# A fifth place in the hi/lo split ring for passes 1 to 4, held in the pass-0 `hj_hi`/`hj_lo` buffers

A Trainium2 kernel in raw Bass, reviewed for correctness before it was run.

## The reference

~~~python
import numpy as np
import jax
import jax.numpy as jnp
def _softmax(x, axis=-1):
    return jax.nn.softmax(x, axis=axis)
def _gelu(x):
    return jax.nn.gelu(x, approximate=True)
def _silu(x):
    return jax.nn.silu(x)
def _sigmoid(x):
    return jax.nn.sigmoid(x)
def _layernorm(x, axis=-1, eps=1e-05):
    m = jnp.mean(x, axis=axis, keepdims=True)
    v = jnp.var(x, axis=axis, keepdims=True)
    return (x - m) / jnp.sqrt(v + eps)
def _scatter_add(tgt, idx, src, axis=0):
    return tgt.at[idx].add(src)
def _segment_sum(src, seg, n):
    return jax.ops.segment_sum(src, seg, n)
kernel_name = 'mk_adj_preln_d4_adj_r2_e48ccd'
def setup_inputs(seed: int=0):
    np.random.seed(seed)
    _w = jnp.asarray
    def _rec_inputs():
        import jax
        import jax.numpy as jnp
        _gk = jax.random.key(seed)
        x = -0.0005207 + 1.001 * jax.random.normal(jax.random.fold_in(_gk, 1), (4096, 128), jnp.float32)
        _a = jax.random.bernoulli(jax.random.fold_in(_gk, 2), 0.000976562, (4096, 4096))
        _a = jnp.logical_or(_a, jnp.swapaxes(_a, -1, -2))
        _a = jnp.logical_or(_a, jnp.eye(4096, dtype=bool))
        _af = _a.astype(jnp.float32)
        _af = _af * jax.random.uniform(jax.random.fold_in(_gk, 3), (4096, 4096), jnp.float32, 0.05, 1)
        adj = _af
        return (x, adj)
    x, adj = _rec_inputs()
    def _L0_gnn_setup():
        import jax, jax.numpy as jnp
        import numpy as np
        N = 8192
        IN_DIM = 128
        OUT_DIM = 128
        def _message(X, A, W):
            deg = jnp.sum(A, axis=1, keepdims=True)
            A_norm = A / jnp.where(deg > 0, deg, 1.0)
            return A_norm @ X @ W
        key = jax.random.key(seed)
        k1, k2, k3, k4 = jax.random.split(key, 4)
        X = jax.random.normal(k1, (N, IN_DIM), dtype=jnp.float32)
        A = jax.random.uniform(k2, (N, N), dtype=jnp.float32)
        W_in = jax.random.normal(k3, (IN_DIM, OUT_DIM), dtype=jnp.float32) / np.sqrt(IN_DIM)
        W_out = jax.random.normal(k4, (IN_DIM, OUT_DIM), dtype=jnp.float32) / np.sqrt(IN_DIM)
        return {'X': X, 'A': A, 'W_in': W_in, 'W_out': W_out}
    _L0_gnn_all = _L0_gnn_setup()
    _L0_gnn_in = {k: v for k, v in _L0_gnn_all.items() if k in ('W_in', 'W_out')}
    del _L0_gnn_all
    def _L1_gnn_setup():
        import jax, jax.numpy as jnp
        import numpy as np
        N, E, D = (4096, 4096, 128)
        key = jax.random.key(seed)
        k1, k2 = jax.random.split(key)
        X = jax.random.normal(k1, (N, D), dtype=jnp.float32)
        H = jax.random.uniform(k2, (N, E), dtype=jnp.float32)
        return {'X': X, 'H': H}
    _L1_gnn_all = _L1_gnn_setup()
    _L1_gnn_in = {k: v for k, v in _L1_gnn_all.items() if k in ()}
    del _L1_gnn_all
    def _L2_gnn_setup():
        import jax, jax.numpy as jnp
        import numpy as np
        N = 8192
        F_IN = 128
        F_OUT = 128
        key = jax.random.key(seed)
        k1, k2, k3 = jax.random.split(key, 3)
        x = jax.random.normal(k1, (N, F_IN), dtype=jnp.float32)
        adj = jax.random.uniform(k2, (N, N), dtype=jnp.float32)
        stdv = 1.0 / np.sqrt(F_OUT)
        w = jax.random.uniform(k3, (2 * F_IN, F_OUT), dtype=jnp.float32, minval=-stdv, maxval=stdv)
        return {'input': x, 'adj': adj, 'weight': w}
    _L2_gnn_all = _L2_gnn_setup()
    _L2_gnn_in = {k: v for k, v in _L2_gnn_all.items() if k in ('weight',)}
    del _L2_gnn_all
    def _L3_gnn_setup():
        import jax, jax.numpy as jnp
        import numpy as np
        N = 8192
        U = 128
        AVG_DEGREE = 32
        key = jax.random.key(seed)
        kx, ka, kw = jax.random.split(key, 3)
        x = jax.random.normal(kx, (N, U), dtype=jnp.float32)
        adj = (jax.random.uniform(ka, (N, N)) < AVG_DEGREE / N).astype(jnp.float32)
        W = jax.random.normal(kw, (U, U), dtype=jnp.float32) * 0.05
        b = jnp.zeros((U,), dtype=jnp.float32)
        return {'x': x, 'adj': adj, 'W': W, 'b': b}
    _L3_gnn_all = _L3_gnn_setup()
    _L3_gnn_in = {k: v for k, v in _L3_gnn_all.items() if k in ('W', 'b')}
    del _L3_gnn_all
    return {'x': x, 'adj': adj, 'L0_gnn_W_in': _L0_gnn_in['W_in'], 'L0_gnn_W_out': _L0_gnn_in['W_out'], 'L2_gnn_weight': _L2_gnn_in['weight'], 'L3_gnn_W': _L3_gnn_in['W'], 'L3_gnn_b': _L3_gnn_in['b']}
def reference(x, adj, L0_gnn_W_in, L0_gnn_W_out, L2_gnn_weight, L3_gnn_W, L3_gnn_b):
    import jax
    import jax.numpy as jnp
    def _L0_gnn_ref(X, A, W_in, W_out):
        import jax, jax.numpy as jnp
        import numpy as np
        N = 8192
        IN_DIM = 128
        OUT_DIM = 128
        def _message(X, A, W):
            deg = jnp.sum(A, axis=1, keepdims=True)
            A_norm = A / jnp.where(deg > 0, deg, 1.0)
            return A_norm @ X @ W
        X_in = _message(X, A, W_in)
        X_out = _message(X, A.T, W_out)
        return X_in + X_out
    def _L1_gnn_ref(X, H):
        import jax, jax.numpy as jnp
        import numpy as np
        N, E, D = (4096, 4096, 128)
        msg = jnp.matmul(H.T, X)
        inv_deg = 1.0 / H.sum(axis=0)
        inv_deg = jnp.where(jnp.isinf(inv_deg), 0.0, inv_deg)
        return msg * inv_deg[:, None]
    def _L2_gnn_ref(input, adj, weight):
        import jax, jax.numpy as jnp
        import numpy as np
        N = 8192
        F_IN = 128
        F_OUT = 128
        support = adj @ input
        h = jnp.concatenate([input, support], axis=1)
        return h @ weight
    def _L3_gnn_ref(x, adj, W, b):
        import jax, jax.numpy as jnp
        import numpy as np
        N = 8192
        U = 128
        AVG_DEGREE = 32
        adj = jax.lax.stop_gradient(adj)
        neigh1 = adj @ x
        x1 = jax.nn.swish(neigh1 @ W + b)
        neigh2 = adj @ x1
        x2 = jax.nn.swish(neigh2 @ W + b)
        return x2
    h = jnp.maximum(_layernorm(x, axis=-1), 0.0)
    x = x + _L0_gnn_ref(h, adj, L0_gnn_W_in, L0_gnn_W_out)
    h = jnp.maximum(_layernorm(x, axis=-1), 0.0)
    x = x + _L1_gnn_ref(h, adj)
    h = jnp.maximum(_layernorm(x, axis=-1), 0.0)
    x = x + _L2_gnn_ref(h, adj, L2_gnn_weight)
    h = jnp.maximum(_layernorm(x, axis=-1), 0.0)
    x = x + _L3_gnn_ref(h, adj, L3_gnn_W, L3_gnn_b)
    return x
_drawn_inputs = setup_inputs
def setup_inputs(seed=0):
    import zlib
    import numpy as np
    out = dict(_drawn_inputs(seed))
    spreads = {'L3_gnn_b': (0.0, 0.1)}
    factors = {}
    for name, (base, spread) in spreads.items():
        noise = np.random.default_rng([zlib.crc32(name.encode()), seed]).standard_normal(out[name].shape)
        drawn = base * np.exp(spread * noise) if base else spread * noise
        out[name] = jnp.asarray(drawn.astype(out[name].dtype))
    for name, factor in factors.items():
        out[name] = (out[name] * factor).astype(out[name].dtype)
    return out
~~~

## The kernel before

This version passed the check below.

Parts that the change does not touch are left out, as marked.

~~~python
from contextlib import ExitStack
import concourse.bass as bass
from concourse import mybir
P = 128
BANK = 512
F32 = mybir.dt.float32
F32R = mybir.dt.float32r
ALU = mybir.AluOpType
ACT = mybir.ActivationFunctionType
AX = mybir.AxisListType
FLT_MAX = 3.4028234663852886e38
EPS = 1e-5
def gnn_stack_kernel(nc, x_in, adj, w_in, w_out, w_l2, w_l3, b_l3, out):
    N, D = x_in.shape
    assert D == P and N == 4096
    T = N // P
    WIDE = 1024
    SL = N // WIDE
    TS = WIDE // P
    GT = BANK // P
    NG = T // GT
    SUP = N // BANK
    SLOTS = SUP * 4
    LAG = 2
    NRAW = 5
    RING0 = 4
    KEEP = 2
    PAIRS = (T - KEEP) // 2
# ... lines 29 to 31 left out
    adjT = nc.dram_tensor("adjT_scratch", [SL, T, P, WIDE], F32, kind="Internal").ap()
    adjT_v = adjT.rearrange("s t p c -> p s t c")
    ctx = ExitStack()
    with ctx:
        def sb(name, shape, dt=F32):
            return ctx.enter_context(nc.sbuf_tensor(name, shape, dt))
        def sem(name):
            return ctx.enter_context(nc.semaphore(name))
        raw = sb("raw", [P, NRAW, 2, WIDE])
        hi = sb("hi", [P, 4, WIDE], F32R)
        lo = sb("lo", [P, 4, WIDE], F32R)
        stage = sb("stage", [P, 4, 2, BANK])
        h_hi = sb("h_hi", [P, T * P], F32R)
        h_lo = sb("h_lo", [P, T * P], F32R)
        KEEP_AT = nc.sbuf_base
        g_hi = sb("g_hi", [P, T * P], F32R)
        g_lo = sb("g_lo", [P, T * P], F32R)
        hj_hi = sb("hj_hi", [P, WIDE], F32R)
        hj_lo = sb("hj_lo", [P, WIDE], F32R)
        keep = nc.alloc_sbuf_tensor_at("keep", [P, KEEP, N], F32, offset=KEEP_AT)
        acc = sb("acc", [P, N])
# ... lines 53 to 82 left out
        psP = ctx.enter_context(nc.psum_tensor("psP", [P, 2, BANK], F32))
        psT = ctx.enter_context(nc.psum_tensor("psT", [P, 2, BANK], F32))
        psQ = ctx.enter_context(nc.psum_tensor("psQ", [P, 2, BANK], F32))
        psE = ctx.enter_context(nc.psum_tensor("psE", [P, 2, BANK], F32))
# ... lines 87 to 114 left out
        c1_step = sem("c1_step")
        a_hi = sem("a_hi")
        a_lo = sem("a_lo")
        a_used = sem("a_used")
        p_half = sem("p_half")
        p_out = sem("p_out")
# ... lines 121 to 125 left out
        ln_rstd = sem("ln_rstd")
        half_ok = sem("half_ok")
        hn_ok = sem("hn_ok")
        pool_late = sem("pool_late")
        hs_hi = sem("hs_hi")
        hs_lo = sem("hs_lo")
        ht_done = sem("ht_done")
        ht_out = sem("ht_out")
        g_done = sem("g_done")
        g_out = sem("g_out")
        g_used = sem("g_used")
        part_out = sem("part_out")
        y_ok = sem("y_ok")
        o_ok = sem("o_ok")
        o_out = sem("o_out")
        def f32(ap):
            return ap.bitcast(F32)
        def cols(t, first, n):
            return t[:, bass.ds(first, n)]
        def base(p):
            return T * SL * (p - 1)
        RAW_PASS0 = [16 * SL * SUP // 2 if s < RING0 else 0 for s in range(NRAW)]
        RAW_CHUNK = PAIRS // NRAW * 16
        def slot(m):
            return (m + RING0) % NRAW
        def raw_count(kk):
            return RAW_PASS0[slot(kk)] + (kk // NRAW + 1) * 16
        def raw_visit(m):
            return SL * RAW_CHUNK + raw_count(m)
        def tile1(oc, k):
            if k < KEEP:
                return keep[:, k, bass.ds(oc * WIDE, WIDE)]
            return raw[:, slot((k - KEEP) // 2), k % 2, :]
        def tile2(n):
            return raw[:, slot(n // 2), n % 2, :]
        def nat_tile(r, first=0, n=WIDE):
            return raw[:, (r // 2) % RING0, r % 2, first:first + n]
        def nat_landed(J, r):
            return raw_in[(r // 2) % RING0], (J * SUP // 2 if isinstance(J, int) else J * (SUP // 2)) * 16 + (r // 8 + 1) * 16
        def t_dst(q):
            return stage[:, q % 4, :, :]
        def hn_view(g):
            return acc[:, g * BANK:(g + 1) * BANK]
        def hi_on_act(q, last):
            return q % 4 != 0 if last else q % 2 == 1
        ACT_HI = SLOTS // 2
        LN0, LN1, LN2, LN3 = 0, NG, 2 * NG, 3 * NG
        E0 = 2 * SL + NG
        VISITS = [
# ... lines 175 to 178 left out
        TILES = [(v, J * TS + j) for v, visit in enumerate(VISITS) for J in visit[2] for j in range(TS)]
        END = [sum(TS * len(visit[2]) for visit in VISITS[:v + 1]) for v in range(len(VISITS))]
        LAST2 = 3
        HOP2 = 8
        TAIL = 19
        BOTH = [v for v, visit in enumerate(VISITS) if visit[3]]
        PARTS = [v for v, (p, c, Js, both) in enumerate(VISITS) if len(Js) < SL]
# ... lines 186 to 189 left out
        NEVER = (-1000, -1000)
# ... lines 191 to 194 left out
        SOONER = dict(STEPS2, rows=(1, 2), add=(3, 4), stats=(4, 5), aggregate=(5, 7), norm=(7, 9),
# ... lines 196 to 202 left out
        def split_count(p, k):
# ... lines 204 to 206 left out
            return NG * p + 2 * made + k % TS // GT + 1
        def chunks_done(v):
            return 2 * SL + v + 1
        def e_index(v, i):
# ... lines 211 to 219 left out
        def _(sp):
            def load_super(J, I, guard):
                for half in range(2):
                    s = (2 * I + half) % RING0
                    if guard and half == 0:
                        sp.wait_ge(nat_used, J * SLOTS + I * 4 - 4)
                    sp.dma_start(raw[:, s, :, :],
                                 adj_t[:, 4 * I + 2 * half:4 * I + 2 * half + 2, bass.ds(J * WIDE, WIDE)]
                                 ).then_inc(raw_in[s], 16)
            def store_half(J, I, h):
# ... lines 230 to 233 left out
            def load_pair(oc, kk):
                sp.dma_start(raw[:, slot(kk), :, :], adj_t[:, KEEP + 2 * kk:KEEP + 2 * kk + 2, bass.ds(oc * WIDE, WIDE)]
                             ).then_inc(raw_in[slot(kk)], 16)
            def slab(J, first=False, last=False):
                for I in range(SUP):
                    if I + 1 < SUP:
                        load_super(J, I + 1, guard=not (first and I == 0))
                    elif not last:
                        load_super(J + 1, 0, guard=True)
                    if last and 1 <= I <= SL:
# ... lines 244 to 254 left out
            sp.dma_start(x[:, BANK:WIDE].rearrange("p (t d) -> p t d", d=P), x_t[:, GT:TS, :]).then_inc(x_loaded[1], 16)
            load_super(0, 0, guard=False)
            sp.dma_start(x[:, WIDE:2 * WIDE].rearrange("p (t d) -> p t d", d=P), x_t[:, TS:2 * TS, :]).then_inc(x_loaded[2], 16)
            sp.dma_start(x[:, 2 * WIDE:].rearrange("p (t d) -> p t d", d=P), x_t[:, 2 * TS:, :]).then_inc(x_loaded[3], 16)
# ... lines 259 to 264 left out
            slab(SL - 1, last=True)
            def load_chunk(oc, lead):
                for kk in range(PAIRS):
                    if lead and kk < 3:
                        continue
                    if lead and kk < NRAW:
                        if kk == 3:
                            sp.wait_ge(nat_used, SL * SLOTS)
                    elif kk >= NRAW:
                        sp.wait_ge(a_lo, oc * T + KEEP + 2 * (kk - NRAW) + 2)
                    else:
# ... lines 276 to 278 left out
            with sp.Fori(1, SL) as oc:
                load_chunk(oc, False)
            for h in range(2):
                sp.wait_ge(stored[h], 16 * SL * SUP)
            for m in range(len(TILES) // 2):
                if m >= NRAW:
                    sp.wait_ge(a_lo, base(2) + 2 * (m - NRAW) + 2)
                else:
                    sp.wait_ge(a_lo, base(2) - T + KEEP + 2 * (m + PAIRS - NRAW) + 2)
                v, k = TILES[2 * m]
                sp.dma_start(raw[:, slot(m), :, :], adjT_v[:, VISITS[v][1], k:k + 2, :]).then_inc(raw_in[slot(m)], 16)
        @block.gpsimd
        def _(pool):
            pool.memset(ident[:, :], 0.0).then_inc(ident_zero, 1)
            pool.wait_ge(ident_zero, 1)
            pool.affine_select(out=ident[:, :], in_=ident[:, :], compare_op=ALU.not_equal, fill=1.0,
                               base=0, pattern=[[-1, P]], channel_multiplier=1).then_inc(ident_ok, 1)
            pool.memset(minus_half[:, :], -0.5).then_inc(half_ok, 1)
            pool.wait_ge(half_ok, 1)
            def norm_factors(i, index):
# ... lines 299 to 301 left out
                pool.tensor_tensor(rstd[:, i, :], var_eps[:, i, :], minus_half[:, :], ALU.pow).then_inc(ln_rstd, 1)
            def normalise(i, index, first_col, dst, first_dst):
                norm_factors(i, index)
                pool.wait_ge(ln_rstd, index + 1)
                for t in range(GT):
                    ins = pool.tensor_scalar(dst[:, first_dst + t * P:first_dst + (t + 1) * P],
                                             x[:, first_col + t * P:first_col + (t + 1) * P],
                                             meanvar[:, i, t, 0:1], rstd[:, i, t:t + 1],
# ... lines 310 to 321 left out
            for J in range(1, SL):
                if J < SL - 1:
                    if J == 1:
                        pool.wait_ge(hs_lo, NG)
                    else:
                        pool.wait_ge(t_used, J * SLOTS)
                    pool.tensor_copy(hj_hi[:, :], f32(cols(h_hi, J * WIDE, WIDE))).then_inc(hj_hi_ok, 1)
                slab(J - 1)
            for I in range(SUP):
                if I >= 2:
                    G = I - 2
# ... lines 333 to 368 left out
        def _(act):
# ... lines 370 to 377 left out
            def natural_hi(J, q, first):
# ... lines 379 to 381 left out
                if not (first and q < 2):
                    act.wait_ge(nat_used, g - 1)
                act.activation(hi[:, q % 2, :], nat_tile(q), ACT.Copy,
                               accum_out=rs_part[:, bass.ds(J, 1), q:q + 1].rearrange("p a b -> p (a b)")).then_inc(nat_hi, 1)
            def slab(J, first=False, last=False):
                natural_hi(J, 0, first)
                if first:
                    split_h(1, pt[:, BANK:2 * BANK], LN0 + 1, ACT.Relu)
                if not first:
                    for b in range(2):
                        if b == 0:
                            act.wait_ge(p_half, J)
                        else:
                            act.wait_ge(nat_used, J * SLOTS)
                        act.activation(pt[:, b * BANK:(b + 1) * BANK], psP[:, b, :], ACT.Copy).then_inc(p_out, 1)
                for q in range(SLOTS):
                    g = J * SLOTS + q
# ... lines 399 to 404 left out
                    for b in range(2):
                        act.wait_ge(t_done, 2 * g + b + 1)
                        act.activation(t_dst(q)[:, b, :], psT[:, b, :], ACT.Copy,
                                       accum_out=cs_part[:, bass.ds(J, 1), (2 * u + b) * SUP + q // 4:(2 * u + b) * SUP + q // 4 + 1]
                                       .rearrange("p a b -> p (a b)")).then_inc(t_out, 1)
                    if hi_on_act(q, last):
                        act.wait_ge(t_out, 2 * g + 2)
                        if not (first and q < 2):
                            act.wait_ge(t_used, g - 1)
                        act.activation(hi[:, 2 + q % 2, :].rearrange("p (b c) -> p b c", b=2), t_dst(q),
                                       ACT.Copy).then_inc(t_hi_act, 1)
                    if q == 0 and not first and not last:
                        act.wait_ge(t_used, J * SLOTS)
                        act.activation(hj_lo[:, :], f32(cols(h_lo, J * WIDE, WIDE)), ACT.Copy).then_inc(hj_lo_ok, 1)
                    if last and u == 3 and q // 4 >= 3:
                        split_group(1, q // 4 - 3)
# ... lines 421 to 428 left out
            def copy_product(count, ready):
                for b in range(2):
                    if b == 0:
                        act.wait_ge(p_half, count)
                    else:
                        act.wait_ge(*ready)
                    act.activation(pt[:, b * BANK:(b + 1) * BANK], psP[:, b, :], ACT.Copy).then_inc(p_out, 1)
            def lead_splits(p, k):
                if p == 2 and k == 3:
# ... lines 438 to 441 left out
                    if k == (AFTER0 if p == 1 else LAST1)["split"][i]:
                        split_group(p, NG - 2 + i)
            def transposed_norms(c, k):
                for i in range(2):
                    if k == AFTER1["turn_out"][i]:
                        act.wait_ge(ht_done, 2 * (c - 1) + i + 1)
                        act.activation(norm_view(i), psT[:, i, :], ACT.Relu).then_inc(ht_out, 1)
                    if k == AFTER1["w_top_out"][i]:
                        act.wait_ge(g_done, 2 * (c - 1) + i + 1)
                        act.activation(z_view(i), psQ[:, i, :], ACT.Copy).then_inc(g_out, 1)
            def chunk(oc, lead=False, last=False):
                for k in range(T):
                    n = oc * T + k
                    if k % 2 == 0 and k >= KEEP:
                        kk = (k - KEEP) // 2
                        act.wait_ge(raw_in[slot(kk)], oc * RAW_CHUNK + raw_count(kk))
                    if lead and k == 0:
                        act.wait_ge(keep_in, 16 * SL)
                    if lead and k < 4:
                        if k == 0:
                            act.wait_ge(nat_used, SL * SLOTS)
                        if k == 2:
                            act.wait_ge(t_used, SL * SLOTS)
                    else:
                        act.wait_ge(a_used, n - 3)
                    act.activation(hi[:, k % 4, :], tile1(oc, k), ACT.Copy).then_inc(a_hi, 1)
                    if k == 1:
                        if lead:
                            copy_product(SL, (nat_used, SL * SLOTS))
                        else:
                            act.wait_ge(pool_late, 2 * oc - 1)
                            copy_product(SL + oc, (a_used, oc * T))
                    if lead:
                        lead_splits(1, k)
                    else:
                        transposed_norms(oc, k)
                    if last and k % GT == 0 and 2 <= k // GT < NG - 2:
                        split_group(2, k // GT - 2)
                if lead:
                    for h in range(2):
                        act.wait_ge(stored[h], 16 * SL * SUP)
            chunk(0, lead=True)
            with act.Fori(1, SL - 1) as oc:
                chunk(oc)
            chunk(SL - 1, last=True)
            for n in range(len(TILES) + TAIL):
                if n < len(TILES):
                    if n % 2 == 0:
                        act.wait_ge(raw_in[slot(n // 2)], raw_visit(n // 2))
                    act.wait_ge(a_used, base(2) + n - 3)
                    act.activation(hi[:, n % 4, :], tile2(n), ACT.Copy).then_inc(a_hi, 1)
                if n < T:
                    if n == 1:
                        act.wait_ge(pool_late, 2 * SL - 1)
                        copy_product(2 * SL, (a_used, base(2)))
                    lead_splits(2, n)
                    transposed_norms(SL, n)
                v = due(n, "copy", 0)
                if v is not None:
                    if v not in PARTS:
                        copy_product(chunks_done(v), (a_used, base(2) + END[v]))
                v = due(n, "part", 0)
                if v is not None:
                    if v in BOTH:
                        c = VISITS[v][1]
                        if v in PARTS:
                            act.wait_ge(p_out, 2 * chunks_done(v))
                        if v == BOTH[0]:
                            act.wait_ge(hs_lo, 3 * NG)
                        act.wait_ge(a_used, base(2) + END[v])
                        for b in range(2):
                            act.activation(acc[:, c * WIDE + b * BANK:c * WIDE + (b + 1) * BANK], psQ[:, b, :],
                                           ACT.Copy).then_inc(part_out, 1)
                for i in range(2):
                    v = due(n, "silu", i)
                    if v is not None:
                        act.wait_ge(e_used, e_index(v, i) + 1)
                        act.activation(y_view(i), z_view(i), ACT.Silu).then_inc(y_ok, 1)
                    v = due(n, "split", i)
                    if v is not None and v < HOP2:
                        g = 2 * VISITS[v][1] + i
                        gs = slice(g * BANK, (g + 1) * BANK)
# ... lines 524 to 526 left out
                        else:
                            act.wait_ge(y_ok, 2 * (v - LAST2 - 1) + i + 1)
                            act.activation(h_hi[:, gs], y_view(i), ACT.Copy).then_inc(hs_hi, 1)
                    v = due(n, "store", i)
                    if v is not None and v >= HOP2:
                        g = 2 * VISITS[v][1] + i
                        act.wait_ge(o_ok, 2 * (v - HOP2) + i + 1)
# ... lines 534 to 537 left out
        def _(dve):
# ... lines 539 to 542 left out
            def ln_b(i):
                for t in range(GT):
                    ins = dve.bn_aggr(meanvar[:, i, t, :], stats[:, i, t, :])
                ins.then_inc(ln_mv, 1)
            def ln_d(i, index, rows, dst):
                dve.wait_ge(ln_rstd, index + 1)
                for t in range(GT):
                    ins = dve.tensor_scalar(dst(t), rows(t), meanvar[:, i, t, 0:1], rstd[:, i, t:t + 1],
                                            op0=ALU.subtract, op1=ALU.mult)
                ins.then_inc(hn_ok, 1)
# ... lines 553 to 587 left out
            def natural_lo(J, q):
                g = J * SLOTS + q
                dve.wait_ge(nat_hi, g + 1)
                dve.tensor_tensor(lo[:, q % 2, :], nat_tile(q), f32(hi[:, q % 2, :]), ALU.subtract).then_inc(nat_lo, 1)
            def add_q(J, I, first):
                dve.wait_ge(t_used, J * SLOTS + 4 * I + 4)
                a = acc[:, I * BANK:(I + 1) * BANK]
                if first and I < SUP - 1:
                    dve.tensor_copy(a, psQ[:, I % 2, :]).then_inc(q_added, 1)
                else:
                    if I == SUP - 1:
                        dve.wait_ge(acc_zero, 1)
                    dve.wait_ge(q_added, J * SUP + I + 1 - SUP if I < SUP - 1 else J * SUP + I)
                    dve.tensor_tensor(a, psQ[:, I % 2, :], a, ALU.add).then_inc(q_added, 1)
            def slab(J, first=False, last=False):
                natural_lo(J, 0)
                if first:
                    split_h(1, pt[:, BANK:2 * BANK], LN0 + 1, True)
                for q in range(SLOTS):
# ... lines 607 to 612 left out
                    if not by_act:
                        dve.wait_ge(t_out, 2 * g + 2)
                        if not (first and q < 2):
                            dve.wait_ge(t_used, g - 1)
                    hi_t = hi[:, ring_t, :].rearrange("p (b c) -> p b c", b=2)
                    lo_t = lo[:, ring_t, :].rearrange("p (b c) -> p b c", b=2)
                    if not by_act:
                        dve.tensor_copy(hi_t, t_dst(q)).then_inc(t_hi, 1)
# ... lines 621 to 627 left out
                    if not first:
                        if q == 1:
                            add_q(J - 1, SUP - 1, False)
                            dve.wait_ge(cs_den_ok, J)
                            dve.reciprocal(cs_inv[:, :], cs_den[:, :]).then_inc(cs_inv_ok, 1)
# ... lines 633 to 686 left out
            def last_of_pass0(k):
                if k == 0:
                    add_q(SL - 1, SUP - 1, False)
                    row_factors(NG - 1)
                if k == 2:
# ... lines 692 to 725 left out
                    if k == plan["aggregate"][i]:
                        ln_b(i)
            def norm_waits(e, ln, k, plan):
                for i in range(2):
                    if k == plan["stats"][i]:
                        dve.wait_ge(e_used, e + i + 1)
                    if k == plan["aggregate"][i]:
                        dve.wait_ge(ln_stats, ln + i + 1)
            def lead_splits(p, k):
                if p == 2 and k == 3:
                    split_group(p, NG - 4)
                if k == 5:
                    split_group(p, NG - 3)
                for i in range(2):
                    if k == (AFTER0 if p == 1 else LAST1)["split"][i]:
                        split_group(p, NG - 2 + i)
            def chunk(oc, lead=False, last=False):
                for k in range(T):
                    if lead:
                        norm_waits(2 * SL + NG - 2, LN1 + NG - 2, k, AFTER0)
                    else:
                        norm_waits(E0 + 2 * (oc - 1), LN2 + 2 * (oc - 1), k, AFTER1)
                    dve.wait_ge(a_hi, oc * T + k + 1)
                    dve.tensor_tensor(lo[:, k % 4, :], tile1(oc, k), f32(hi[:, k % 4, :]),
                                      ALU.subtract).then_inc(a_lo, 1)
                    if lead:
                        lead_splits(1, k)
                        last_of_pass0(k)
                    else:
                        last_chunk(oc, k, AFTER1)
                    if last and k % GT == 0 and 2 <= k // GT < NG - 2:
                        split_group(2, k // GT - 2)
            chunk(0, lead=True)
            with dve.Fori(1, SL - 1) as oc:
                chunk(oc)
            chunk(SL - 1, last=True)
            for n in range(len(TILES) + TAIL):
                if n < T:
                    norm_waits(E0 + 2 * (SL - 1), LN2 + 2 * (SL - 1), n, LAST1)
                for i in range(2):
                    v = due(n, "stats", i)
                    if v is not None:
                        dve.wait_ge(e_used, e_index(v, i) + 1)
                    v = due(n, "aggregate", i)
                    if v is not None:
                        dve.wait_ge(ln_stats, LN3 + 2 * v + i + 1)
                if n < len(TILES):
                    dve.wait_ge(a_hi, base(2) + n + 1)
                    dve.tensor_tensor(lo[:, n % 4, :], tile2(n), f32(hi[:, n % 4, :]),
                                      ALU.subtract).then_inc(a_lo, 1)
                if n < T:
                    lead_splits(2, n)
                    last_chunk(SL, n, LAST1)
                    if n == LAST1["norm"][1]:
                        ln_d(1, LN2 + 2 * SL - 1, x_rows(N - BANK), lambda t: pt[:, BANK + t * P:BANK + (t + 1) * P])
                v = due(n, "copy", 0)
                if v is not None and v in PARTS:
                    c = VISITS[v][1]
                    dve.wait_ge(part_out, 2 * (BOTH.index(max(w for w in BOTH if VISITS[w][1] == c and w < v)) + 1))
                    for b in range(2):
                        if b == 0:
                            dve.wait_ge(p_half, chunks_done(v))
                        else:
                            dve.wait_ge(a_used, base(2) + END[v])
                        bs = slice(b * BANK, (b + 1) * BANK)
                        dve.tensor_tensor(pt[:, bs], psP[:, b, :], acc[:, c * WIDE + b * BANK:c * WIDE + (b + 1) * BANK],
                                          ALU.add).then_inc(p_out, 1)
                for i in range(2):
                    v = due(n, "add", i)
                    if v is not None:
                        col = VISITS[v][1] * WIDE + i * BANK
                        dve.wait_ge(e_done, e_index(v, i) + 1)
# ... lines 798 to 804 left out
                    v = due(n, "stats", i)
                    if v is not None:
                        ln_a(i, x_rows(VISITS[v][1] * WIDE + i * BANK))
                    v = due(n, "aggregate", i)
                    if v is not None:
                        ln_b(i)
                    if due(n, "norm", i) is not None:
                        ln_d(i, LN3 + 2 * LAST2 + i, x_rows(VISITS[LAST2][1] * WIDE + i * BANK),
                             lambda t: stage[:, i, 0, t * P:(t + 1) * P])
                    v = due(n, "split", i)
                    if v is not None and v < HOP2:
                        dve.wait_ge(hs_hi, 3 * NG + 2 * v + i + 1)
                        g = 2 * VISITS[v][1] + i
                        gs = slice(g * BANK, (g + 1) * BANK)
                        if v <= LAST2:
                            dve.scalar_tensor_tensor(g_lo[:, gs], norm_view(i), 0.0, f32(g_hi[:, gs]), op0=ALU.max,
                                                     op1=ALU.subtract).then_inc(hs_lo, 1)
                        else:
                            dve.tensor_tensor(h_lo[:, gs], y_view(i), f32(h_hi[:, gs]), ALU.subtract).then_inc(hs_lo, 1)
                    v = due(n, "out", i)
                    if v is not None and v >= HOP2:
                        g = 2 * VISITS[v][1] + i
                        gs = slice(g * BANK, (g + 1) * BANK)
                        dve.wait_ge(y_ok, 2 * (v - LAST2 - 1) + i + 1)
                        dve.tensor_tensor(x[:, gs], y_view(i), x[:, gs], ALU.add).then_inc(o_ok, 1)
        @block.tensor
        def _(pe):
            def product(dst, w_hi, w_lo, m_hi, m_lo, first, last):
                pe.matmul(dst, w_hi, m_hi, start=first, stop=False)
                pe.matmul(dst, w_hi, m_lo, start=False, stop=False)
                return pe.matmul(dst, w_lo, m_hi, start=False, stop=last)
            half = [slice(b * BANK, (b + 1) * BANK) for b in range(2)]
            def tile_product(k, r, first, last, chunks, w_hi=h_hi, w_lo=h_lo):
                wh, wl = w_hi[:, k * P:(k + 1) * P], w_lo[:, k * P:(k + 1) * P]
                if first or last:
                    for b in range(2):
                        if first and chunks is not None:
                            pe.wait_ge(p_out, 2 * chunks - 1 + b)
                        end = product(psP[:, b, :], wh, wl, hi[:, r, half[b]], lo[:, r, half[b]], first, last)
                        if last and b == 0:
                            end.then_inc(p_half, 1)
                    return end
                return both_banks(psP, r, wh, wl, False, False)
            def both_banks(dst, r, wh, wl, first, last):
                for m in (hi, lo):
                    for b in range(2):
                        pe.matmul(dst[:, b, :], wh, m[:, r, half[b]], start=first and m is hi, stop=False)
                for b in range(2):
                    end = pe.matmul(dst[:, b, :], wl, hi[:, r, half[b]], start=False, stop=last)
                return end
            def rows(i, t):
                return pt[:, i * BANK + t * P:i * BANK + (t + 1) * P]
            def row_product(e, bank, src, w):
                for t in range(GT):
                    end = pe.matmul(psE[:, bank, t * P:(t + 1) * P], src(t), w[:, :], start=True, stop=True)
                end.then_inc(e_done, 1)
            pe.wait_ge(ident_ok, 1)
            def q_product(J, q, hj):
                I, u = q // 4, q % 4
                g = J * SLOTS + q
                pe.wait_ge(t_lo, g + 1)
                if u == 0 and not (isinstance(J, int) and J == 0 and I < 2):
                    pe.wait_ge(q_added, J * SUP + I - 1)
                for b in range(2):
                    j = 2 * u + b
                    wh, wl = hj(j)
                    bs = slice(b * BANK, (b + 1) * BANK)
                    end = product(psQ[:, I % 2, :], wh, wl, hi[:, 2 + q % 2, bs], lo[:, 2 + q % 2, bs],
                                  first=(j == 0), last=(j == TS - 1))
                end.then_inc(t_used, 1)
            def transposes(J, q):
                g = J * SLOTS + q
# ... lines 877 to 880 left out
                for b in range(2):
# ... lines 882 to 884 left out
                    for r in range(4):
                        end = pe.transpose(psT[:, b, r * P:(r + 1) * P],
                                           nat_tile(4 * I + r, j * P, P), ident[:, :])
                    end.then_inc(t_done, 1)
            def slab(J, first=False, last=False):
                if first or last:
                    hj = lambda j: (h_hi[:, (J * TS + j) * P:(J * TS + j + 1) * P], h_lo[:, (J * TS + j) * P:(J * TS + j + 1) * P])
                else:
                    hj = lambda j: (hj_hi[:, j * P:(j + 1) * P], hj_lo[:, j * P:(j + 1) * P])
                for q in range(SLOTS + LAG):
                    g = J * SLOTS + q
                    I, u = q // 4, q % 4
                    if q < SLOTS:
# ... lines 898 to 901 left out
                        pe.wait_ge(nat_lo, g + 1)
                        tile_product(q, q % 2, q == 0, q == SLOTS - 1,
                                     None if first else J).then_inc(nat_used, 1)
                    if q == SLOTS + LAG - 1 and not last:
# ... lines 906 to 915 left out
                    if last and u == 3 and 1 <= I < SUP:
                        G = I - 1
# ... lines 918 to 927 left out
            def last_of_pass0(k):
                if k == 2:
                    G = NG - 1
# ... lines 931 to 938 left out
            def last_chunk(c, k):
                for i in range(2):
                    if k == 4 + i:
                        pe.wait_ge(p_out, 2 * (SL + c) - 1 + i)
                        pe.wait_ge(e_used, E0 + 2 * (c - 1) + i - 1)
                        for t in range(GT):
                            end = pe.transpose(psE[:, i, t * P:(t + 1) * P], rows(i, t), ident[:, :])
                        end.then_inc(e_done, 1)
                    if k == AFTER1["turn"][i]:
                        pe.wait_ge(hn_ok, LN2 + 2 * (c - 1) + i + 1)
                        for t in range(GT):
                            end = pe.transpose(psT[:, i, t * P:(t + 1) * P], rows(i, t), ident[:, :])
                        end.then_inc(ht_done, 1)
                    if k == AFTER1["w_top"][i]:
                        pe.wait_ge(ht_out, 2 * (c - 1) + i + 1)
                        for t in range(GT):
                            end = pe.matmul(psQ[:, i, t * P:(t + 1) * P], stage[:, i, 0, t * P:(t + 1) * P], w2a[:, :],
                                            start=True, stop=True)
                        end.then_inc(g_done, 1)
            def chunk(oc, lead=False, last=False):
                for k in range(T):
                    if lead and k % GT == 0:
                        pe.wait_ge(hs_lo, NG + k // GT + 1)
                    pe.wait_ge(a_lo, oc * T + k + 1)
                    tile_product(k, k % 4, k == 0, k == T - 1, SL + oc).then_inc(a_used, 1)
                    if lead:
                        last_of_pass0(k)
                    else:
                        last_chunk(oc, k)
            chunk(0, lead=True)
            with pe.Fori(1, SL - 1) as oc:
                chunk(oc)
            chunk(SL - 1, last=True)
            for n in range(len(TILES) + TAIL):
                if n < len(TILES):
                    v, k = TILES[n]
                    p, c, Js, both = VISITS[v]
                    first, last = n == END[v] - TS * len(Js), n == END[v] - 1
                    if k % GT == 0:
                        pe.wait_ge(hs_lo, split_count(p, k))
                    pe.wait_ge(a_lo, base(2) + n + 1)
                    if k // TS in both:
                        if k % GT == 0:
                            pe.wait_ge(hs_lo, split_count(p + 1, k))
                        opens = n == END[v] - TS * len(both)
                        if opens and v == BOTH[0]:
                            pe.wait_ge(g_out, 2 * SL)
                        elif opens:
                            pe.wait_ge(part_out, 2 * BOTH.index(v))
                        u_hi, u_lo = (g_hi, g_lo) if p == 2 else (h_hi, h_lo)
                        both_banks(psQ, n % 4, u_hi[:, k * P:(k + 1) * P], u_lo[:, k * P:(k + 1) * P], opens, last)
                    w_hi, w_lo = (g_hi, g_lo) if p == 3 else (h_hi, h_lo)
                    tile_product(k, n % 4, first, last, chunks_done(v) - 1, w_hi, w_lo).then_inc(a_used, 1)
                if n < T:
                    last_chunk(SL, n)
                for i in range(2):
                    v = due(n, "rows", i)
                    if v is not None:
                        pe.wait_ge(p_out, 2 * chunks_done(v) - 1 + i)
                        pe.wait_ge(e_used, e_index(v, i) - 1)
                        row_product(e_index(v, i), i, lambda t: rows(i, t), w2b if v <= LAST2 else w3)
_OUTS = [((4096, 128), "float32")]
_INS = ["x", "adj", "L0_gnn_W_in", "L0_gnn_W_out", "L2_gnn_weight", "L3_gnn_W", "L3_gnn_b"]
def kernel(**inputs):
    import numpy as _np
    import concourse.bacc as _bacc
    from concourse import mybir as _mybir
    from concourse.bass_utils import run_bass_kernel_spmd as _run
    nc = _bacc.Bacc("TRN2", target_bir_lowering=False, num_devices=1)
    arrays, args = {}, []
    for name in _INS:
        a = _np.ascontiguousarray(inputs[name])
        arrays[f"in_{name}_dram"] = a
        args.append(nc.dram_tensor(f"in_{name}_dram", a.shape, _mybir.dt.from_np(a.dtype), kind="ExternalInput").ap())
    for i, (shape, dtype) in enumerate(_OUTS):
        dt = _mybir.dt.from_np(_np.dtype(dtype))
        args.append(nc.dram_tensor(f"out_{i}_dram", shape, dt, kind="ExternalOutput").ap())
# ... lines 1016 to 1019 left out
~~~

## The change

After pass 0 the two buffers `hj_hi` and `hj_lo`, which held one slab's h operand, have no further use. The change takes them as a fifth place of the ring of split adjacency tiles, so the Scalar and Vector engines can prepare one more tile ahead of the tensor engine. Pass 1 has 32 tiles per chunk and a hardware loop over chunks, so each chunk uses a fixed pattern: five places for twenty tiles, then four places for twelve. The later passes are unrolled and use `n % 5`. Each wait on `a_used` is derived from how long ago the place was last filled.

~~~diff
--- before.py
+++ after.py
@@ -145,8 +145,19 @@
         def base(p):
             return T * SL * (p - 1)
         RAW_PASS0 = [16 * SL * SUP // 2 if s < RING0 else 0 for s in range(NRAW)]
         RAW_CHUNK = PAIRS // NRAW * 16
+        PLACES1 = [k % 5 if k < 20 else k % 4 for k in range(T)]
+        def place2(n):
+            return n % 5
+        def turn1(k):
+            return next(d for d in range(1, T + 1) if PLACES1[(k - d) % T] == PLACES1[k])
+        def turn2(n):
+            return 5 if n >= 5 else turn1(n)
+        def hi_at(place):
+            return hi[:, place, :] if place < 4 else hj_hi[:, :]
+        def lo_at(place):
+            return lo[:, place, :] if place < 4 else hj_lo[:, :]
         def slot(m):
             return (m + RING0) % NRAW
         def raw_count(kk):
             return RAW_PASS0[slot(kk)] + (kk // NRAW + 1) * 16
@@ -461,11 +472,11 @@
                         if k == 0:
                             act.wait_ge(nat_used, SL * SLOTS)
                         if k == 2:
                             act.wait_ge(t_used, SL * SLOTS)
-                    else:
-                        act.wait_ge(a_used, n - 3)
-                    act.activation(hi[:, k % 4, :], tile1(oc, k), ACT.Copy).then_inc(a_hi, 1)
+                    elif not (lead and k == 4):
+                        act.wait_ge(a_used, n - turn1(k) + 1)
+                    act.activation(hi_at(PLACES1[k]), tile1(oc, k), ACT.Copy).then_inc(a_hi, 1)
                     if k == 1:
                         if lead:
                             copy_product(SL, (nat_used, SL * SLOTS))
                         else:
@@ -487,10 +498,10 @@
             for n in range(len(TILES) + TAIL):
                 if n < len(TILES):
                     if n % 2 == 0:
                         act.wait_ge(raw_in[slot(n // 2)], raw_visit(n // 2))
-                    act.wait_ge(a_used, base(2) + n - 3)
-                    act.activation(hi[:, n % 4, :], tile2(n), ACT.Copy).then_inc(a_hi, 1)
+                    act.wait_ge(a_used, base(2) + n - turn2(n) + 1)
+                    act.activation(hi_at(place2(n)), tile2(n), ACT.Copy).then_inc(a_hi, 1)
                 if n < T:
                     if n == 1:
                         act.wait_ge(pool_late, 2 * SL - 1)
                         copy_product(2 * SL, (a_used, base(2)))
@@ -745,9 +756,9 @@
                         norm_waits(2 * SL + NG - 2, LN1 + NG - 2, k, AFTER0)
                     else:
                         norm_waits(E0 + 2 * (oc - 1), LN2 + 2 * (oc - 1), k, AFTER1)
                     dve.wait_ge(a_hi, oc * T + k + 1)
-                    dve.tensor_tensor(lo[:, k % 4, :], tile1(oc, k), f32(hi[:, k % 4, :]),
+                    dve.tensor_tensor(lo_at(PLACES1[k]), tile1(oc, k), f32(hi_at(PLACES1[k])),
                                       ALU.subtract).then_inc(a_lo, 1)
                     if lead:
                         lead_splits(1, k)
                         last_of_pass0(k)
@@ -770,9 +781,9 @@
                     if v is not None:
                         dve.wait_ge(ln_stats, LN3 + 2 * v + i + 1)
                 if n < len(TILES):
                     dve.wait_ge(a_hi, base(2) + n + 1)
-                    dve.tensor_tensor(lo[:, n % 4, :], tile2(n), f32(hi[:, n % 4, :]),
+                    dve.tensor_tensor(lo_at(place2(n)), tile2(n), f32(hi_at(place2(n))),
                                       ALU.subtract).then_inc(a_lo, 1)
                 if n < T:
                     lead_splits(2, n)
                     last_chunk(SL, n, LAST1)
@@ -835,23 +846,24 @@
                 return pe.matmul(dst, w_lo, m_hi, start=False, stop=last)
             half = [slice(b * BANK, (b + 1) * BANK) for b in range(2)]
             def tile_product(k, r, first, last, chunks, w_hi=h_hi, w_lo=h_lo):
                 wh, wl = w_hi[:, k * P:(k + 1) * P], w_lo[:, k * P:(k + 1) * P]
+                r_hi, r_lo = hi_at(r), lo_at(r)
                 if first or last:
                     for b in range(2):
                         if first and chunks is not None:
                             pe.wait_ge(p_out, 2 * chunks - 1 + b)
-                        end = product(psP[:, b, :], wh, wl, hi[:, r, half[b]], lo[:, r, half[b]], first, last)
+                        end = product(psP[:, b, :], wh, wl, r_hi[:, half[b]], r_lo[:, half[b]], first, last)
                         if last and b == 0:
                             end.then_inc(p_half, 1)
                     return end
                 return both_banks(psP, r, wh, wl, False, False)
             def both_banks(dst, r, wh, wl, first, last):
-                for m in (hi, lo):
+                for m, opens in ((hi_at(r), first), (lo_at(r), False)):
                     for b in range(2):
-                        pe.matmul(dst[:, b, :], wh, m[:, r, half[b]], start=first and m is hi, stop=False)
+                        pe.matmul(dst[:, b, :], wh, m[:, half[b]], start=opens, stop=False)
                 for b in range(2):
-                    end = pe.matmul(dst[:, b, :], wl, hi[:, r, half[b]], start=False, stop=last)
+                    end = pe.matmul(dst[:, b, :], wl, hi_at(r)[:, half[b]], start=False, stop=last)
                 return end
             def rows(i, t):
                 return pt[:, i * BANK + t * P:i * BANK + (t + 1) * P]
             def row_product(e, bank, src, w):
@@ -959,9 +971,9 @@
                 for k in range(T):
                     if lead and k % GT == 0:
                         pe.wait_ge(hs_lo, NG + k // GT + 1)
                     pe.wait_ge(a_lo, oc * T + k + 1)
-                    tile_product(k, k % 4, k == 0, k == T - 1, SL + oc).then_inc(a_used, 1)
+                    tile_product(k, PLACES1[k], k == 0, k == T - 1, SL + oc).then_inc(a_used, 1)
                     if lead:
                         last_of_pass0(k)
                     else:
                         last_chunk(oc, k)
@@ -985,11 +997,11 @@
                             pe.wait_ge(g_out, 2 * SL)
                         elif opens:
                             pe.wait_ge(part_out, 2 * BOTH.index(v))
                         u_hi, u_lo = (g_hi, g_lo) if p == 2 else (h_hi, h_lo)
-                        both_banks(psQ, n % 4, u_hi[:, k * P:(k + 1) * P], u_lo[:, k * P:(k + 1) * P], opens, last)
+                        both_banks(psQ, place2(n), u_hi[:, k * P:(k + 1) * P], u_lo[:, k * P:(k + 1) * P], opens, last)
                     w_hi, w_lo = (g_hi, g_lo) if p == 3 else (h_hi, h_lo)
-                    tile_product(k, n % 4, first, last, chunks_done(v) - 1, w_hi, w_lo).then_inc(a_used, 1)
+                    tile_product(k, place2(n), first, last, chunks_done(v) - 1, w_hi, w_lo).then_inc(a_used, 1)
                 if n < T:
                     last_chunk(SL, n)
                 for i in range(2):
                     v = due(n, "rows", i)
~~~

## The check

The check is the build for the chip, then a run in the instruction-level simulator with its race detector on. The run must end, and the outputs must be finite and agree with the reference within bounds. The ways it can end:

A. it passes
B. a data race: two accesses to the same memory (SBUF, PSUM or DRAM) that nothing orders, a PSUM bank conflict among them
C. a semaphore race: a wait that different increments can meet, or an increment or clear that is not ordered with a wait and can change what the wait sees
D. deadlock or hang: instructions wait on each other for ever, whether the build finds the cycle, the simulator stops, or the run times out
E. NaN or inf turns up in an output or on the way
F. wrong values: finite, but they differ from the reference by more than the check allows
G. a read of memory that was never written or still holds another tile's data, or an access out of bounds
H. the build refuses the kernel: no space, an operand or instruction that the hardware rules do not allow, or a check of the builder such as low-precision accumulation
I. the chip stops the program with an error

## The review, before the run

**Place table.** `PLACES1` runs 0..4 four times for k=0..19, then 0..3 three times for k=20..31. `turn1` gives:
- 4 for k=0..3, whose previous users are k=28..31 of the chunk before;
- 17 for k=4, previous user k=19;
- 5 for k=5..23;
- 4 for k=24..31.

`a_used` reaches m+1 when tile m is done. So `act.wait_ge(a_used, n - turn1(k) + 1)` waits for exactly the tile that last held the place. At k=4 the target is oc*32-12, which is tile 19 of the previous chunk. The smallest value in the loop, at oc=1 and k=4, is 20.

**Pass 1 to pass 2.** `place2(0..4)` equals `PLACES1[0..4]`, and `turn2` uses `turn1` there. At n=0 the wait is 128-3=125, so tile 124 (k=28, place 0) is done. From n=5 the distance is 5. Safe.

**lo ring and hi readers.** DVE writes `lo_at` only after `a_hi` reaches this tile. ACT raised that after its own `a_used` wait, so the tensor engine's reads of the old lo are ordered. DVE's read of the old hi precedes `a_lo`, which precedes `a_used`.

**First use of `hj_*`.** In the lead chunk k=4 has no wait of its own. At k=2 ACT already did `act.wait_ge(t_used, SL * SLOTS)`, which covers every `q_product` that read `hj_hi` or `hj_lo`. Pool's and ACT's fills of them came before those reads. DVE's write of `hj_lo` follows through `a_hi`. Safe.

**Overlay.** `keep` starts at `KEEP_AT` and takes 2×4096×4 = 32 KiB, exactly `g_hi` plus `g_lo`. `hj_hi` begins after it, so the fifth place does not touch `keep`.

**Work that leaned on the old lag.** In the last chunk `split_group(2, k // GT - 2)` replaces h columns at k=8, 12, 16, 20. It needs tiles k-8..k-5 finished. The old wait proved tiles through k-4. The new one proves through k-5: at k=8 tiles 0..3, at k=20 tiles 12..15. That is exactly enough, with no margin. DVE's `h_lo` part follows ACT's `a_hi`. In pass 2, n=3 waits for 128, so groups 4 and later are clear of pass 1. The copies of `psP` and `psQ` keep their explicit `p_half`, `a_used` and `g_done` waits.

**raw ring.** Reloads wait on `a_lo`, which follows both readers; unchanged.

**Deadlock.** Every changed wait asks for the same count as before or less. Increments are unchanged, so no new cycle can form. Only PE raises `a_used`.

**Operands.** `hj_hi[:, :]` and `hi[:, place, :]` are both [128, 1024] F32R. Slicing an AP again is already done in `t_dst(q)[:, b, :]`. ACT and DVE write the fifth place as F32R, as they do for `hi` and `lo`. In pass 0 `r` is `q % 2`, so `hi_at` selects the old places.

**Accumulation.** `both_banks` now passes `opens` with hi and False with lo. That gives the same start flags on the same matmuls, which matters because the Trainium skill's PSUM page says a starting matmul resets the written bits of its bank. The name is local to the function. `both_banks(psQ, place2(n), ...)` precedes the `tile_product` that raises `a_used`, so both readers are covered. Numerics are unchanged.

**Least trust.** The omitted helpers and schedules come first: `z_view` and `y_view` must not lie in `hj_*`, and where the distance is five no ACT step may rely on the ring's wait alone for DVE or PE work issued after the `a_lo` or `a_used` increment of the tile five back. The visible uses place the normalised view in `stage`, which has room for all three views. The visible hand-offs (`ht_done`, `g_done`, `e_used`, `y_ok`, `part_out`) are explicit. The zero-margin h rewrite is next, and its arithmetic closes.

Chances: A 82%, B 9%, C 1%, D 2%, E 1%, F 2%, G 1%, H 2%, I 0%.

Forecast: A

## The result

The version passed the check.

## Which parts matter

Each of these was run through the same check:

- the change without its part at lines 465 to 492 (from `else:`) of the kernel before: failed with a data race ("RaceCondition: Single-core race (core 0) / WRITE(hi) without proper synchronization with prior op READ(hi) which is DVE instruction #585, but this WRITE is only synchronized with DVE instructions through #580. / Prior Instruction I-5540 : DVE TensorTensor wait:S[a_hi]>=6 out=[dt.float32r@lo_set:[[4096, 128], [1, 1024]]] in=[dt.float32@raw_set+1024:[[10240, 128], [1, 1024]], dt.float32@hi_set:[[4096, 128], [1, 1024]]] op=AluOpType.subtract  update:S[a_lo]++1")
- the change without its part at lines 843 to 853 (from `end = product(psP[:, b, :], wh, wl, hi[:, r, half[b]], lo[:, r, half[b`) of the kernel before: was refused by the build ("IndexError: index 4 for dimension 1 is out of range [0, 4) for [128, 4, 1024]. Note bass does not support negative indexing. /   line 980, in _: chunk(0, lead=True) /   line 975, in chunk: tile_product(k, PLACES1[k], k == 0, k == T - 1, SL + oc).then_inc(a_used, 1)")
- the change without its part at lines 963 to 991 (from `tile_product(k, k % 4, k == 0, k == T - 1, SL + oc).then_inc(a_used, 1`) of the kernel before: failed with a data race ("RaceCondition: Single-core race (core 0) / READ(hi) without proper synchronization with prior op WRITE(hi) which is Activation instruction #485, but this READ is only synchronized with Activation instructions through #484. / Prior Instruction I-3095 : ACT Activation wait:S[a_used]>=1 out=[dt.float32r@hi_set:[[4096, 128], [1, 1024]]] in=[dt.float32@raw_set+1024:[[10240, 128], [1, 1024]], 0, 1, 0] func=ActivationFunctionType.Copy  update:S[a_hi]++1")

## Why

The change holds because three engines use one place table, and every reuse of a place comes after a wait that covers its last use. The full version passed the build, the simulator and its race detector.

**Reuse distance in pass 1.** ACT waits with `act.wait_ge(a_used, n - turn1(k) + 1)`. `turn1` is 4 for k=0..3, 17 for k=4, 5 for k=5..23 and 4 for k=24..31. A wait for n-d+1 proves that tile n-d is done, and tile n-d is the place's last holder.

The modulo `% T` in `turn1` covers the loop edge. At oc=1, k=0 the wait is 32-4+1=29, so tile 28 (place 0) is finished. At k=4 the wait is 20, which k=3 already exceeds with 35-4+1=32.

A flat distance of 5 would break this (not run). At k=24 it would wait for 20 and prove tile 19, while place 0 still holds tile 20.

**The same table on all engines.** Two runs with a part left out decide this.

- With ACT's part left out, ACT writes `hi[:, k % 4, :]` while DVE reads `hi_at(PLACES1[k])`. The race names a DVE read of place 0 with `S[a_hi]>=6`, which is lead-chunk k=5. ACT's next old-style write of place 0 is at k=8, with a wait for `a_used` 5. That proves tiles through 4 and no later one, so DVE's k=5 read is unordered.
- With PE's `k % 4` kept, PE's tile 4 reads place 0 after `a_lo` 5. The named prior write has `wait:S[a_used]>=1` and place 0, which is ACT's k=5 (5-5+1=1). Nothing orders that write before PE's read.

**Indexing the fifth place.** `hi` has four places, so place 4 must go through `hi_at` to `hj_hi`. Without that in `tile_product` and `both_banks`, the build stopped with `index 4 for dimension 1 is out of range [0, 4)`.

**First use of `hj_hi` and `hj_lo`.** `elif not (lead and k == 4)` gives k=4 of the lead chunk no `a_used` wait. ACT has already passed `act.wait_ge(t_used, SL * SLOTS)` at k=2, so every `q_product` that read these buffers is done. DVE's write of `hj_lo` follows through `a_hi`.

**Pass 1 into pass 2.** `place2(n)` matches `PLACES1` for n=0..4, and `turn2` borrows `turn1` there. At n=4 the wait is 128+4-17+1=116, which proves tile 115, k=19 of the last chunk. From n=5 the distance is 5.

**Rewriting h in the last chunk.** `split_group(2, k // GT - 2)` runs at k=8, 12, 16 and 20. The wait now proves tiles through k-5, and the group being replaced ends at k-5. One place more would leave that group's last tile unproved by this wait (not run).

**Accumulation.** `both_banks` opens banks only with the hi operand, as before, through the pair `(hi_at(r), first), (lo_at(r), False)`.

The evidence does not settle several points. No run changes a wait alone, whether by shifting it by one or by restoring one at lead k=4. The body of `split_group` and the `due` schedules are left out above, so the zero margin rests on the count and the clean full run. Whether the fifth place saves time is not shown.

## On a chip

No run on a chip is shown, so the gain in time and the float32r numerics on silicon stay open. The Trainium skill's PSUM page says the hardware does not arbitrate when two engines access one bank and quadrant together; the code keeps its explicit `p_half`, `a_used` and `p_out` waits there, but the only run shown with the looser lead is the simulator's.

## The review in hindsight

The forecast was right. The deciding step was to write out `turn1` for all 32 tiles and check each wait against the tile that last held the place, across the loop edge and into pass 2. Finding the `t_used` wait at k=2 closed the one place that lost its wait.

The review also saw that the lag of five tiles leaves the rewrite of h in the last chunk with no spare tile, and it named all four values of k and wrote out the tiles for the first and the last.

Its target for k=4 inside the loop, tile 19 of the previous chunk, is right. It could have added that in program order ACT has already waited for 32 at k=3 of oc=1, so that wait adds nothing.

The review took agreement between the engines mostly for granted. The two races in the left-out runs show that the kernel fails without this agreement.

## What to carry to other kernels

When a ring changes its number of places, change the writer, every reader and the reuse wait together. The runs above show a data race when either the first writer or the last reader keeps the old index. If the trip count is not a multiple of the ring size, write out the reuse distance for every tile, including across the loop's back edge and into the next phase. Check also the code that relied on the old distance without a wait of its own, such as buffers rewritten a fixed number of tiles later.
